# A change to a kernel

A Trainium2 kernel in raw Bass. Each change is traced through the code before it is run; then its result is given, and at the end why.

## The inputs

The reference program's inputs, by name, type and shape:

~~~text
L0_attn_u: float32 [4, 2048, 512]
L0_attn_W_omega: float32 [64, 512]
L0_attn_b_omega: float32 [64]
L0_attn_W_zeta: float32 [64, 512]
L0_attn_b_zeta: float32 [64]
L0_attn_W_B: float32 [128, 512]
L0_attn_b_B: float32 [128]
L0_attn_C: float32 [512, 128]
L0_attn_D_mat: float32 [512, 512]
L0_ffn_W_r: float32 [512, 512]
L0_ffn_W_k: float32 [512, 512]
L0_ffn_W_v: float32 [512, 512]
L0_ffn_mu_r: float32 [512]
L0_ffn_mu_k: float32 [512]
L0_c: float32 [4, 512]
L0_wmod: float32 [512, 3072]
~~~

## The kernel

This version passes the check below. Parts that the changes do not touch are left out, as marked.

~~~python
from contextlib import ExitStack
import numpy as np
import concourse.bass as bass
from concourse import mybir
F32 = mybir.dt.float32
F32R = mybir.dt.float32r
ALU = mybir.AluOpType
ACT = mybir.ActivationFunctionType
B, T, D, M = 4, 2048, 512, 64
P = 128
KC = D // P
CHUNK, UNIT, HALF = 512, 256, 256
CPB = T // CHUNK
UPB = T // UNIT
NCHUNK, NUNIT = B * CPB, B * UPB
TPU, TPC = UNIT // P, CHUNK // P
TOP = 4
DT, OMEGA_MIN, OMEGA_MAX, EPS, GATE_MIN = 0.01, 1e-4, 100.0, 1e-5, 0.25
EXP_CAP = 1e30
A_K, A_R, B_K, B_R, FIRST_K, FIRST_R, SHIFT, NTAB = 0, 4, 8, 12, 16, 20, 24, 28
STEP_ZETA, STEP_OMEGA, STEP_RECIPROCAL = 1, 3, 5
STEP_PREFIX = STEP_RECIPROCAL + 11 + 4 * (TOP - 1) + 5 * ((HALF >> TOP).bit_length() - 1)
STEP_ROOTS = STEP_PREFIX + 6
STEPS = STEP_ROOTS + 2 * (TOP - 1) + 5
EDGES = 2 + 3 * (UPB - 1)
def build(nc, d):
    ctx = ExitStack()
    with ctx:
        def sb(name, shape, dt=F32):
            return ctx.enter_context(nc.sbuf_tensor(name, shape, dt))
        def sem(name):
            return ctx.enter_context(nc.semaphore(name))
        proj = [sb(f"proj_{n}", [P, KC, 256], F32R) for n in ("hi", "lo")]
        wd = [sb(f"wd_{n}", [P, KC, D], F32R) for n in ("hi", "lo")]
        wc = [sb(f"wc_{n}", [P, D], F32R) for n in ("hi", "lo")]
        wk = [sb(f"wk_{n}", [P, KC, D], F32R) for n in ("hi", "lo")]
        wr = [sb(f"wr_{n}", [P, KC, D], F32R) for n in ("hi", "lo")]
        wv = [sb(f"wv_{n}", [P, KC, D], F32R) for n in ("hi", "lo")]
        ident = sb("ident", [P, P])
        scan_bias = sb("scan_bias", [P, 4])
        y_bias = sb("y_bias", [P, 1])
        mu = sb("mu", [P, 2, KC])
        one_minus_mu = sb("one_minus_mu", [P, 2, KC])
        silu_c = sb("silu_c", [P, KC, B])
        c_in = sb("c_in", [P, KC, B])
        tab_h = sb("tab_h", [P, B, 2 * KC])
        tab_m = sb("tab_m", [P, B, NTAB])
        cb1 = sb("cb1", [P, B, KC])
        cur_h = sb("cur_h", [P, 2 * KC])
        cur_m = sb("cur_m", [P, NTAB])
        gate_a = sb("gate_a", [P, D])
        gate_b = sb("gate_b", [P, D])
        minus_half = sb("minus_half", [P, TPC])
        x_in = sb("x_in", [P, TPC, D])
        gate_cols = sb("gate_cols", [P, 3, 2, B * D // P])
        sum1 = sb("sum1", [P, TPC])
        norm_bias1 = sb("norm_bias1", [P, TPC])
        neg_mean1 = sb("neg_mean1", [P, TPC])
        sq1 = sb("sq1", [P, TPC])
        var1 = sb("var1", [P, TPC])
        square_out1 = sb("square_out1", [P, 2, D], mybir.dt.bfloat16)
        square_out2 = sb("square_out2", [P, 2, D], mybir.dt.bfloat16)
        rstd1 = sb("rstd1", [P, TPC])
        h_full = sb("h_full", [P, KC, CHUNK])
        h = [[sb(f"h_{n}{i}", [P, KC, CHUNK], F32R) for n in ("hi", "lo")] for i in range(2)]
        x2 = sb("x2", [P, 4, TPU, D])
        sum2 = sb("sum2", [P, TPU])
        neg_mean2 = sb("neg_mean2", [P, TPU])
        sq2 = sb("sq2", [P, TPU])
        var2 = sb("var2", [P, TPU])
        rstd2 = sb("rstd2", [P, TPU])
        xn2 = sb("xn2", [P, TPU, D])
        last_n = sb("last_n", [P, KC])
        mix_full = sb("mix_full", [P, 2, KC, UNIT])
        mix = [mix_full[:, n] for n in range(2)]
        mixs = [[sb(f"mix_{n}_{w}", [P, KC, UNIT], F32R) for w in ("hi", "lo")] for n in "kr"]
        kk = sb("kk", [P, 2, 2 * UNIT])
        kks = [sb(f"kk_{m}", [P, KC, UNIT], F32R) for m in ("hi", "lo")]
        rt = sb("rt", [P, TPU, D])
        om_pos = sb("om_pos", [P, HALF])
        om_exp = sb("om_exp", [P, HALF])
        ze = sb("ze", [P, HALF])
        hh = sb("hh", [P, HALF])
        ee = sb("ee", [P, HALF])
        f0 = sb("f0", [P, 2, 2, HALF])
        tree = [None] + [sb(f"tree{l}", [P, 2, 3, HALF >> l]) for l in range(1, TOP + 1)]
        prefix = sb("prefix", [P, 2, 2, 3, HALF >> TOP])
        tmp0 = sb("tmp0", [P, 384])
        tmp1 = sb("tmp1", [P, 384])
        state = sb("state", [P, 3, HALF + 1])
        xs = sb("xs", [P, CHUNK])
        xss = [sb(f"xs_{m}", [P, CHUNK], F32R) for m in ("hi", "lo")]
        stage = [x2[:, 0:2].rearrange("p a t n -> p (a t) n"), x2[:, 2:4].rearrange("p a t n -> p (a t) n"),
                 mix_full[:, :].rearrange("p a k t -> p (a k t)").rearrange("p (k n) -> p k n", k=KC),
                 xs[:, :].unsqueeze(1)]
        def banks(name):
            return ctx.enter_context(nc.psum_tensor(name, [P, 2, 512], F32))
        ps_kr, ps_tv, ps_pt, ps_cd = banks("ps_kr"), banks("ps_tv"), banks("ps_pt"), banks("ps_cd")
        s_c = sem("s_c")
        s_const = sem("s_const")
        s_stage = [sem(f"s_stage{i}") for i in range(len(stage))]
        s_cut_hi, s_cut = sem("s_cut_hi"), sem("s_cut")
        s_mod = sem("s_mod")
        s_row = sem("s_row")
        s_cols = sem("s_cols")
        s_tab_h, s_tab_m = sem("s_tab_h"), sem("s_tab_m")
        s_gate_in = sem("s_gate_in")
        s_gate = sem("s_gate")
        s_prep = sem("s_prep")
        s_silu = sem("s_silu")
        s_rows = sem("s_rows")
        s_gate_a, s_gate_b = sem("s_gate_a"), sem("s_gate_b")
        s_pool_const = sem("s_pool_const")
        s_cur_h, s_cur_m = sem("s_cur_h"), sem("s_cur_m")
        s_xin = sem("s_xin")
        s_sum1 = sem("s_sum1")
        s_mean1 = sem("s_mean1")
        s_sq1 = sem("s_sq1")
        s_var1 = sem("s_var1")
        s_rstd1 = sem("s_rstd1")
        s_norm_bias1 = sem("s_norm_bias1")
        s_xn1 = sem("s_xn1")
        s_t1 = sem("s_t1")
        s_h = sem("s_h")
        s_h_hi, s_h_lo = sem("s_h_hi"), sem("s_h_lo")
        s_p = sem("s_p")
        s_pev = sem("s_pev")
        s_wexp = sem("s_wexp")
        s_softln = sem("s_softln")
        s_hh = sem("s_hh")
        s_y_bias = sem("s_y_bias")
        s_rec = sem("s_rec")
        s_xs = sem("s_xs")
        s_xs_hi, s_xs_lo = sem("s_xs_hi"), sem("s_xs_lo")
        s_x2in = [sem(f"s_x2in{r}") for r in range(4)]
        s_cd = sem("s_cd")
        s_gated = sem("s_gated")
        s_x2 = sem("s_x2")
        s_mean2, s_sq2, s_var2 = sem("s_mean2"), sem("s_sq2"), sem("s_var2")
        s_rstd2 = sem("s_rstd2")
        s_xn2 = sem("s_xn2")
        s_t2 = sem("s_t2")
        s_prev = sem("s_prev")
        s_edge = sem("s_edge")
        s_mix = sem("s_mix")
        s_mix_hi = [sem("s_mix_k_hi"), sem("s_mix_r_hi")]
        s_mix_lo = [sem("s_mix_k_lo"), sem("s_mix_r_lo")]
        s_k, s_r, s_v = sem("s_k"), sem("s_r"), sem("s_v")
        s_relu, s_kk = sem("s_relu"), sem("s_kk")
        s_kk_hi, s_kk_lo = sem("s_kk_hi"), sem("s_kk_lo")
        s_rt = sem("s_rt")
        s_rv = sem("s_rv")
        s_rvg = sem("s_rvg")
        s_out = sem("s_out")
        s_stored = sem("s_stored")
        x_rows = d["x"].rearrange("(q i p) n -> q p i n", p=P, i=TPC)
        x_units = d["x"].rearrange("(u i p) n -> u p i n", p=P, i=TPU)
        out_units = d["out"].rearrange("(u i p) n -> u p i n", p=P, i=TPU)
        rows = d["gate_rows"]
        rows_spread = rows.rearrange("g b (q n) -> g (b q) n", n=B * D // P)
        def mod_piece(v):
            return d["wmod"][:, v * D:(v + 1) * D].rearrange("(k p) n -> p k n", p=P)
        def weight_piece(name):
            return d[name].rearrange("(k p) n -> p k n", p=P)
        PIECES = {"sa": 0, "ca": 1, "proj": 2, "wc": 3, "wd": 0, "ga": 1, "sb": 2, "gb": 1, "wr": 0, "cb": 2,
                  "wv": 1, "wk": 2}
        MOD_PART = {"sa": 0, "ca": 1, "ga": 2, "sb": 3, "cb": 4, "gb": 5}
        MODS = [p for p in PIECES if p in MOD_PART]
        WEIGHTS = {"proj": proj, "wd": wd, "wc": wc, "wk": wk, "wr": wr, "wv": wv}
        CUTS = [p for p in PIECES if p in WEIGHTS]
        LANDED, FORMER, landed, owner = {}, {}, {}, {}
        for what, place in PIECES.items():
            landed[place] = landed.get(place, 0) + 16 * (3 if what == "proj" else 1)
            LANDED[what] = landed[place]
            FORMER[what] = owner.get(place)
            owner[place] = what
        def weight_views(what):
            hi, lo = WEIGHTS[what]
            src = stage[PIECES[what]]
            if what == "wc":
                return hi[:, :], lo[:, :], src[:, 0, :]
            return hi[:, :, :], lo[:, :, :], src[:, :, 0:hi.shape[2]]
        block = ctx.enter_context(nc.Block())
        @block.sync
        def _(sp):
            sp.dma_start(c_in[:, :, :], d["c"]).then_inc(s_c, 16)
            sp.dma_start(x_in[:, :, :], x_rows[0]).then_inc(s_xin, 16)
            for what, place in PIECES.items():
                former = FORMER[what]
# ... lines 190 to 199 left out
                elif what == "wc":
                    sp.dma_start(st[:, 0, :], d["wc"]).then_inc(s, 16)
                else:
                    sp.dma_start(st, weight_piece(what)).then_inc(s, 16)
                if what == "ca":
# ... lines 205 to 213 left out
                if what in ("ga", "wk"):
                    q = 1 if what == "ga" else 2
                    sp.wait_ge(s_t1, q * KC)
                    sp.dma_start(x_in[:, :, :], x_rows[q]).then_inc(s_xin, 16)
            sp.wait_ge(s_gate, 1)
            for g in range(2):
# ... lines 220 to 223 left out
            for u in range(3):
                sp.wait_ge(s_cut, CUTS.index("wr" if u < 2 else "wv") + 1)
                sp.dma_start(x2[:, u], x_units[u]).then_inc(s_x2in[u], 16)
            sp.wait_ge(s_t1, 3 * KC)
            sp.dma_start(x_in[:, :, :], x_rows[3]).then_inc(s_xin, 16)
            sp.sem_inc(s_stored, 16)
            for u in range(NUNIT):
# ... lines 231 to 237 left out
                if s % 2 == 1 and u // 2 + 4 < NCHUNK:
                    q = u // 2 + 4
                    sp.wait_ge(s_t1, q * KC)
                    sp.dma_start(x_in[:, :, :], x_rows[q]).then_inc(s_xin, 16)
                sp.wait_ge(s_out, u * TPU + 2 * TPU)
                sp.dma_start(out_units[u], x2[:, u % 4]).then_inc(s_stored, 16)
# ... lines 244 to 247 left out
        def _(pe):
            def product(out, act, weight, acc0=True, acc1=True):
                n = len(act[0])
                mm = None
                for a, w in ((0, 0), (0, 1), (1, 0)):
                    for k in range(n):
                        mm = pe.matmul(out, act[a][k], weight[w][k],
                                       start=acc0 and a == 0 and w == 0 and k == 0,
                                       stop=acc1 and a == 1 and k == n - 1)
                return mm
            def t1_blocks(q, ks):
                for k in ks:
                    for i in range(TPC):
                        mm = pe.transpose(ps_pt[:, k % 2, i * P:(i + 1) * P],
                                          x_in[:, i, k * P:(k + 1) * P], ident[:, :])
                    mm.then_inc(s_t1, 1)
            def projections(q):
                h_q = h[q % 2]
                pe.wait_ge(s_h, q * KC + KC)
                pe.wait_ge(s_h_hi, q * KC + KC)
                pe.wait_ge(s_h_lo, q * KC + KC)
                for m in range(2):
                    product(ps_pt[:, m, :],
                            [[proj[w][:, k, m * P:(m + 1) * P] for k in range(KC)] for w in range(2)],
                            [[h_q[w][:, k, :] for k in range(KC)] for w in range(2)]).then_inc(s_p, 1)
            def h_part(u, banks, tiles=range(TPU)):
                h_q, at = h[(u // 2) % 2], (u % 2) * UNIT
                for i in tiles:
                    t = slice(at + i * P, at + (i + 1) * P)
                    product(banks[:, i, :], [[h_q[w][:, k, t] for k in range(KC)] for w in range(2)],
                            [[wd[w][:, k, :] for k in range(KC)] for w in range(2)], acc1=False)
            def states_part(u, banks, tiles=range(TPU)):
                for i in tiles:
                    t = slice((u % 2) * UNIT + i * P, (u % 2) * UNIT + (i + 1) * P)
                    product(banks[:, i, :], [[xss[w][:, t]] for w in range(2)],
                            [[wc[w][:, :]] for w in range(2)], acc0=False).then_inc(s_cd, 1)
            def t2_blocks(u):
                pe.wait_ge(s_xn2, u * TPU + TPU)
                for k in range(KC):
                    for i in range(TPU):
                        at = (k % 2) * UNIT + i * P
                        mm = pe.transpose(ps_tv[:, k // 2, at:at + P], xn2[:, i, k * P:(k + 1) * P],
                                          ident[:, :])
                    mm.then_inc(s_t2, 1)
            def modulation(what):
                n = MODS.index(what)
                pe.wait_ge(s_stage[PIECES[what]], LANDED[what])
                if n >= 2:
                    pe.wait_ge(s_row, n - 1)
                w = stage[PIECES[what]]
                for k in range(KC):
                    mm = pe.matmul(ps_cd[0:B, n % 2, :], silu_c[:, k, :], w[:, k, :],
                                   start=(k == 0), stop=(k == KC - 1))
                mm.then_inc(s_mod, 1)
            def row_to_columns(what, n):
                pe.wait_ge(s_row, MODS.index(what) + 1)
                if n >= 2:
                    pe.wait_ge(s_tab_h, 1)
                for k in range(KC):
                    mm = pe.transpose(ps_tv[:, n % 2, k * B:(k + 1) * B], rt[0:B, n % 2, k * P:(k + 1) * P],
                                      ident[0:B, 0:B])
                mm.then_inc(s_cols, 1)
            def rest_transposed_in(q):
                for k in (2, 3):
                    pe.wait_ge(s_h, q * KC + k - 1)
                    t1_blocks(q, (k,))
# ... lines 314 to 316 left out
            pe.wait_ge(s_const, 48)
            pe.wait_ge(s_xn1, TPC)
            t1_blocks(0, (0, 1))
            row_to_columns("sa", 0)
# ... lines 321 to 330 left out
            pe.wait_ge(s_pev, 1)
            pe.wait_ge(s_xn1, 2 * TPC)
            t1_blocks(1, (0, 1))
            rest_transposed_in(1)
# ... lines 335 to 345 left out
            pe.wait_ge(s_pev, 2)
            pe.wait_ge(s_xn1, 3 * TPC)
            t1_blocks(2, (0, 1))
            rest_transposed_in(2)
            def k_product(u):
                pe.wait_ge(s_mix_hi[0], u * 2 + 2)
                pe.wait_ge(s_mix_lo[0], u * 2 + 2)
                pe.wait_ge(s_rt, u * TPU + TPU)
                for m in range(KC):
                    mm = product(ps_kr[:, m // 2, (m % 2) * UNIT:(m % 2 + 1) * UNIT],
                                 [[wk[w][:, k, m * P:(m + 1) * P] for k in range(KC)] for w in range(2)],
                                 [[mixs[0][w][:, k, :] for k in range(KC)] for w in range(2)])
                    if m % 2:
                        mm.then_inc(s_k, 1)
            def r_product(u):
                pe.wait_ge(s_mix_hi[1], u * 2 + 2)
                pe.wait_ge(s_mix_lo[1], u * 2 + 2)
                pe.wait_ge(s_relu, u * 2 + 2)
                for i in range(TPU):
                    product(ps_kr[:, i, :],
                            [[mixs[1][w][:, k, i * P:(i + 1) * P] for k in range(KC)] for w in range(2)],
                            [[wr[w][:, k, :] for k in range(KC)] for w in range(2)]).then_inc(s_r, 1)
            def v_product(u):
                pe.wait_ge(s_kk_hi, u * 2 + 2)
                pe.wait_ge(s_kk_lo, u * 2 + 2)
                if u + 1 < NUNIT:
                    pe.wait_ge(s_mix, u * 2 * KC + 4 * KC)
                else:
                    pe.wait_ge(s_rv, u * TPU + TPU)
                for i in range(TPU):
                    product(ps_tv[:, i, :],
                            [[kks[w][:, k, i * P:(i + 1) * P] for k in range(KC)] for w in range(2)],
                            [[wv[w][:, k, :] for k in range(KC)] for w in range(2)]).then_inc(s_v, 1)
            pe.wait_ge(s_cut, len(CUTS))
            pe.wait_ge(s_gated, 2 * TPU)
            for u in range(NUNIT):
# ... lines 382 to 386 left out
                if u % 2 == 0:
# ... lines 388 to 390 left out
                    if u + 2 < NUNIT:
# ... lines 392 to 395 left out
                        states_part(u + 2, ps_cd)
                else:
                    if u + 2 < NUNIT:
                        pe.wait_ge(s_gated, u * TPU + 2 * TPU)
                        h_part(u + 2, ps_cd)
                        states_part(u + 2, ps_cd)
                    if q + 3 < NCHUNK:
                        pe.wait_ge(s_xn1, q * TPC + 4 * TPC)
                        pe.wait_ge(s_pev, q + 3)
                        t1_blocks(q + 3, (0, 1))
# ... lines 406 to 410 left out
        def _(act):
            def sums1(q):
                act.wait_ge(s_xin, q * 16 + 16)
                for i in range(TPC):
                    act.activation(x_in[:, i, :], x_in[:, i, :], ACT.Identity, accum_out=sum1[:, i:i + 1])\
                       .then_inc(s_sum1, 1)
                act.wait_ge(s_sum1, q * TPC + TPC)
                act.activation(neg_mean1[:, :], sum1[:, :], ACT.Identity, scale=-1.0 / D).then_inc(s_mean1, 1)
            def squares(x, neg_mean, scratch, out, count, s_sq):
                for i in range(out.shape[1]):
                    if count + i >= 2:
                        act.wait_ge(s_sq, count + i - 1)
                    act.activation(scratch[:, i % 2, :], x[:, i, :], ACT.Square, bias=neg_mean[:, i:i + 1],
                                   accum_out=out[:, i:i + 1]).then_inc(s_sq, 1)
            def squares1(q):
                act.wait_ge(s_mean1, q + 1)
                squares(x_in, neg_mean1, square_out1, sq1, q * TPC, s_sq1)
            def statistics2(u):
                act.wait_ge(s_x2, u * TPU + TPU)
                act.activation(neg_mean2[:, :], sum2[:, :], ACT.Identity, scale=-1.0 / D).then_inc(s_mean2, 1)
                act.wait_ge(s_mean2, u + 1)
                squares(x2[:, u % 4], neg_mean2, square_out2, sq2, u * TPU, s_sq2)
            def normalise1(q):
                act.wait_ge(s_norm_bias1, q + 1)
                for i in range(TPC):
                    act.activation(x_in[:, i, :], x_in[:, i, :], ACT.Identity, bias=norm_bias1[:, i:i + 1],
                                   scale=rstd1[:, i:i + 1]).then_inc(s_xn1, 1)
            def h_blocks(q, ks):
                if q % CPB == 0:
                    act.wait_ge(s_cur_h, q // CPB + 1)
                if q:
                    act.wait_ge(s_h_lo, q * KC)
                for k in ks:
                    act.wait_ge(s_t1, q * KC + k + 1)
                    act.activation(h_full[:, k, :], ps_pt[:, k % 2, :], ACT.Identity,
                                   bias=cur_h[:, KC + k:KC + k + 1], scale=cur_h[:, k:k + 1]).then_inc(s_h, 1)
            def h_high(q, ks):
                if q >= 2:
                    act.wait_ge(s_cd, q * TPC - TPC)
                for k in ks:
                    act.wait_ge(s_h, q * KC + k + 1)
                    act.activation(h[q % 2][0][:, k, :], h_full[:, k, :], ACT.Identity).then_inc(s_h_hi, 1)
# ... lines 453 to 469 left out
            def softplus_parts(q):
                act.wait_ge(s_pev, q + 1)
                act.activation(om_exp[:, :], om_exp[:, :], ACT.Exp, scale=-1.0).then_inc(s_wexp, 1)
                act.wait_ge(s_wexp, q + 1)
                act.activation(om_exp[:, :], om_exp[:, :], ACT.Ln, bias=1.0).then_inc(s_softln, 1)
            def squared_angle(q):
                act.wait_ge(s_rec, q * STEPS + STEP_OMEGA)
                act.activation(hh[:, :], om_pos[:, :], ACT.Square, scale=DT).then_inc(s_hh, 1)
            def states_out(q):
# ... lines 479 to 486 left out
                if q:
                    act.wait_ge(s_cd, q * TPC)
                act.wait_ge(s_xs, q + 1)
                act.activation(xss[0][:, :], xs[:, :], ACT.Identity).then_inc(s_xs_hi, 1)
# ... lines 491 to 505 left out
            def mix_high(u, n):
                if u:
                    act.wait_ge((s_k, s_r)[n], u * 2)
                for j in range(2):
                    act.wait_ge(s_mix, u * 2 * KC + KC * j + 2 * n + 2)
                    act.activation(mixs[n][0][:, 2 * j:2 * j + 2, :], mix[n][:, 2 * j:2 * j + 2, :], ACT.Identity)\
                       .then_inc(s_mix_hi[n], 1)
            def relu(u):
                if u:
                    act.wait_ge(s_kk_lo, u * 2)
                for i in range(2):
                    act.wait_ge(s_k, u * 2 + i + 1)
                    act.activation(kk[:, i, :], ps_kr[:, i, :], ACT.Relu).then_inc(s_relu, 1)
            def relu_squared(u):
                for i in range(2):
                    act.wait_ge(s_relu, u * 2 + i + 1)
                    act.activation(kk[:, i, :], kk[:, i, :], ACT.Square).then_inc(s_kk, 1)
                if u:
                    act.wait_ge(s_v, u * TPU)
                for i in range(2):
                    act.wait_ge(s_kk, u * 2 + i + 1)
                    act.activation(kks[0][:, 2 * i:2 * i + 2, :], kk[:, i, :].rearrange("p (c t) -> p c t", c=2),
                                   ACT.Identity).then_inc(s_kk_hi, 1)
            def tanh(u):
                act.wait_ge(s_out, u * TPU + TPU)
                for i in range(TPU):
                    act.wait_ge(s_r, u * TPU + i + 1)
                    act.activation(rt[:, i, :], ps_kr[:, i, :], ACT.Tanh, scale=0.5).then_inc(s_rt, 1)
            def weight_high(what):
                act.wait_ge(s_stage[PIECES[what]], LANDED[what])
                hi, _, src = weight_views(what)
                act.activation(hi, src, ACT.Identity).then_inc(s_cut_hi, 1)
            def row_out(what, row):
                act.wait_ge(s_mod, MODS.index(what) + 1)
                act.activation(row, ps_cd[0:B, MODS.index(what) % 2, :], ACT.Identity).then_inc(s_row, 1)
            act.sem_inc(s_rt, TPU)
            act.wait_ge(s_c, 16)
            act.activation(silu_c[:, :, :], c_in[:, :, :], ACT.Exp, scale=-1.0).then_inc(s_silu, 1)
            sums1(0)
            squares1(0)
            act.wait_ge(s_const, 48)
            act.activation(y_bias[:, :], scan_bias[:, 3:4], ACT.Identity, scale=1.0 / DT).then_inc(s_y_bias, 1)
# ... lines 548 to 553 left out
            weight_high("wc")
            weight_high("wd")
            act.wait_ge(s_y_bias, 1)
            projections_out(0)
            softplus_parts(0)
            squared_angle(0)
            row_out("ga", xn2[0:B, 0, :])
            sums1(1)
            squares1(1)
            act.wait_ge(s_cols, 2)
            row_out("sb", rt[0:B, 0, :])
            row_out("gb", xn2[0:B, 1, :])
            normalise1(1)
            weight_high("wr")
            row_out("cb", rt[0:B, 1, :])
            h_blocks(1, range(KC))
            h_high(1, range(KC))
            weight_high("wv")
            weight_high("wk")
            sums1(2)
            states_out(0)
            squares1(2)
            projections_out(1)
            softplus_parts(1)
            squared_angle(1)
            statistics2(0)
            normalise1(2)
            act.wait_ge(s_cut, len(CUTS))
            shifted(0)
            mix_high(0, 0)
            h_blocks(2, (0, 1))
            mix_high(0, 1)
            act.wait_ge(s_xn2, TPU)
            statistics2(1)
            h_high(2, (0, 1))
            h_blocks(2, (2, 3))
            h_high(2, (2, 3))
            for u in range(NUNIT):
                q = u // 2
                next_mix, next_cd, next_t1 = u + 1 < NUNIT, u + 2 < NUNIT, q + 3 < NCHUNK
                relu(u)
                if next_mix:
                    shifted(u + 1)
                if u % 2 == 0:
                    relu_squared(u)
                    if next_mix:
                        mix_high(u + 1, 0)
                    if q + 2 < NCHUNK:
                        projections_out(q + 2)
                    if next_cd:
                        states_out(q + 1)
                    tanh(u)
                    if next_mix:
                        mix_high(u + 1, 1)
                    if q + 2 < NCHUNK:
                        softplus_parts(q + 2)
                    if next_t1:
                        sums1(q + 3)
                    if q + 2 < NCHUNK:
                        squared_angle(q + 2)
                    if next_cd:
                        statistics2(u + 2)
                    if next_t1:
                        squares1(q + 3)
                        normalise1(q + 3)
                else:
                    relu_squared(u)
                    if next_mix:
                        mix_high(u + 1, 0)
                    if next_t1:
                        h_blocks(q + 3, (0, 1))
                        h_high(q + 3, (0, 1))
                    if next_cd:
                        statistics2(u + 2)
                    if next_mix:
                        mix_high(u + 1, 1)
                    if next_t1:
                        h_blocks(q + 3, (2, 3))
                        h_high(q + 3, (2, 3))
                    tanh(u)
        @block.vector
        def _(dve):
            def low(out, full, high, s_low):
                dve.tensor_tensor(out, full, high.bitcast(F32), ALU.subtract).then_inc(s_low, 1)
            def h_low(q, ks):
                for k in ks:
                    dve.wait_ge(s_h_hi, q * KC + k + 1)
                    low(h[q % 2][1][:, k, :], h_full[:, k, :], h[q % 2][0][:, k, :], s_h_lo)
                    yield
            def states_low(q):
                dve.wait_ge(s_xs_hi, q + 1)
                low(xss[1][:, :], xs[:, :], xss[0][:, :], s_xs_lo)
                yield
            def mix_low(u, n):
                for j in range(2):
                    k = slice(2 * j, 2 * j + 2)
                    dve.wait_ge(s_mix_hi[n], u * 2 + j + 1)
                    low(mixs[n][1][:, k, :], mix[n][:, k, :], mixs[n][0][:, k, :], s_mix_lo[n])
                    yield
            def k_low(u):
                for i in range(2):
                    dve.wait_ge(s_kk_hi, u * 2 + i + 1)
                    k = slice(2 * i, 2 * i + 2)
                    low(kks[1][:, k, :], kk[:, i, :].rearrange("p (c t) -> p c t", c=2), kks[0][:, k, :], s_kk_lo)
                    yield
            def new_columns(b, table, cur, s_cur):
                dve.tensor_copy(cur[:, :], table[:, b, :]).then_inc(s_cur, 1)
            def mixes(u):
                b, s = u // UPB, u % UPB
                at = b * EDGES + (0 if s == 0 else 2 + 3 * (s - 1))
                n_edges = 2 if s == 0 else 3
                if s == 0:
                    dve.wait_ge(s_cur_m, b + 1)
                if u:
                    for n in range(2):
                        dve.wait_ge(s_mix_hi[n], u * 2)
                        dve.wait_ge(s_mix_lo[n], u * 2)
                cols = mix_full[:, :, :, 0]
                def both(at):
                    return cur_m[:, at:at + 2 * KC].rearrange("p (n k) -> p n k", n=2)
                if s == 0:
                    dve.tensor_copy(cols, both(FIRST_K)).then_inc(s_edge, 1)
                else:
                    dve.wait_ge(s_edge, at)
                    dve.tensor_tensor(cols, last_n[:, :].unsqueeze(1).broadcast_to([P, 2, KC]), both(B_K), ALU.mult)\
                       .then_inc(s_edge, 1)
                    yield
                    dve.wait_ge(s_edge, at + 1)
                    dve.tensor_tensor(cols, cols, cur_m[:, SHIFT:SHIFT + KC].unsqueeze(1).broadcast_to([P, 2, KC]),
                                      ALU.add).then_inc(s_edge, 1)
                yield
                dve.wait_ge(s_edge, at + n_edges - 1)
                for j in range(2):
                    dve.wait_ge(s_prev, u * 2 + j + 1)
                    if j == 1:
                        dve.tensor_copy(last_n[:, :],
                                        ps_tv[:, :, :].rearrange("p a (c t) -> p (a c) t", c=2)[:, :, UNIT - 1])\
                           .then_inc(s_edge, 1)
                        yield
                    for n, alpha in ((0, A_K), (1, A_R)):
                        for c in range(2):
                            k = 2 * j + c
                            dve.scalar_tensor_tensor(mix[n][:, k, :], ps_tv[:, j, c * UNIT:(c + 1) * UNIT],
                                                     cur_m[:, alpha + k:alpha + k + 1], mix[n][:, k, :],
                                                     ALU.mult, ALU.add).then_inc(s_mix, 1)
                            yield
            def residual(u, banks=ps_cd, gated=xn2):
                b, r = u // UPB, u % 4
                if u % UPB == 0:
                    dve.wait_ge(s_gate_a, b * 16 + 16)
                if gated is xn2 and u:
                    dve.wait_ge(s_t2, u * KC)
                for i in range(TPU):
                    dve.wait_ge(s_cd, u * TPU + i + 1)
                    dve.tensor_tensor(gated[:, i, :], banks[:, i, :], gate_a[:, :], ALU.mult).then_inc(s_gated, 1)
                    yield
                dve.wait_ge(s_x2in[r], u // 4 * 16 + 16)
                for i in range(TPU):
                    dve.wait_ge(s_gated, u * TPU + i + 1)
                    dve.scalar_tensor_tensor(x2[:, r, i, :], gated[:, i, :], 1.0, x2[:, r, i, :], ALU.mult, ALU.add,
                                             accum_out=sum2[:, i:i + 1]).then_inc(s_x2, 1)
                    yield
            def normalise2(u):
                dve.wait_ge(s_rstd2, u + 1)
                for i in range(TPU):
                    dve.tensor_scalar(xn2[:, i, :], x2[:, u % 4, i, :], neg_mean2[:, i:i + 1], rstd2[:, i:i + 1],
                                      ALU.add, ALU.mult).then_inc(s_xn2, 1)
                    yield
            def read_out(u):
                for i in range(TPU):
                    dve.wait_ge(s_v, u * TPU + i + 1)
                    dve.wait_ge(s_rt, u * TPU + TPU + i + 1)
                    dve.scalar_tensor_tensor(rt[:, i, :], rt[:, i, :], 1.0, ps_tv[:, i, :], ALU.add, ALU.mult)\
                       .then_inc(s_rv, 1)
                    yield
            def gated_out(u):
                if u % UPB == 0:
                    dve.wait_ge(s_gate_b, u // UPB * 16 + 16)
                for i in range(TPU):
                    dve.wait_ge(s_rv, u * TPU + TPU + i + 1)
                    dve.tensor_tensor(rt[:, i, :], rt[:, i, :], gate_b[:, :], ALU.mult).then_inc(s_rvg, 1)
                    yield
                for i in range(TPU):
                    dve.wait_ge(s_rvg, u * TPU + i + 1)
                    dve.tensor_tensor(x2[:, u % 4, i, :], x2[:, u % 4, i, :], rt[:, i, :], ALU.add).then_inc(s_out, 1)
                    yield
            def tmp(t, *shape):
                n = int(np.prod(shape))
                if len(shape) == 3:
                    return t[:, 0:n].rearrange("p (a b c) -> p a b c", a=shape[0], b=shape[1])
                return t[:, 0:n].rearrange("p (a b) -> p a b", a=shape[0])
            def recurrence(q):
                base, s, f = q * STEPS, q % CPB, f0[:, q % 2]
                def after(n):
                    dve.wait_ge(s_rec, base + n)
                dve.wait_ge(s_pev, q + 1)
                dve.tensor_scalar(ze[:, :], ze[:, :], EXP_CAP, 1.0, ALU.min, ALU.add).then_inc(s_rec, 1)
                yield
                dve.wait_ge(s_softln, q + 1)
                dve.tensor_tensor(om_pos[:, :], om_pos[:, :], om_exp[:, :], ALU.add).then_inc(s_rec, 1)
                yield
                after(2)
                dve.tensor_scalar(om_pos[:, :], om_pos[:, :], OMEGA_MIN, OMEGA_MAX, ALU.max, ALU.min)\
                   .then_inc(s_rec, 1)
                yield
                dve.wait_ge(s_hh, q + 1)
                after(STEP_ZETA)
                dve.scalar_tensor_tensor(ze[:, :], hh[:, :], 1.0, ze[:, :], ALU.add, ALU.mult).then_inc(s_rec, 1)
                yield
                after(STEP_RECIPROCAL - 1)
                dve.reciprocal(ee[:, :], ze[:, :]).then_inc(s_rec, 1)
                yield
                n, c = STEP_RECIPROCAL, HALF // 2
                e1, e2, h1, h2 = (a[:, i:HALF:2] for a in (ee, hh) for i in range(2))
                f1, f2 = f[:, :, 0:HALF:2], f[:, :, 1:HALF:2]
                m = tree[1]
                neg_e, hf, r = tmp0[:, 0:c], tmp0[:, c:2 * c], tmp(tmp1, 2, c)
                dve.tensor_tensor(m[:, 0, 1, :], h1, h2, ALU.add).then_inc(s_rec, 1)
                yield
                dve.tensor_tensor(hf, h2, f1[:, 1, :], ALU.mult).then_inc(s_rec, 1)
                yield
                dve.tensor_tensor(r[:, 1, :], f1[:, 0, :], f1[:, 1, :], ALU.add).then_inc(s_rec, 1)
                yield
                after(n)
                dve.scalar_tensor_tensor(neg_e, e1, -1.0, e2, ALU.mult, ALU.mult).then_inc(s_rec, 1)
                yield
                after(n + 2)
                dve.tensor_tensor(r[:, 0, :], f1[:, 0, :], hf, ALU.subtract).then_inc(s_rec, 1)
                yield
                after(n + 4)
                dve.scalar_tensor_tensor(m[:, 0, 0, :], h2, -1.0, neg_e, ALU.add, ALU.mult).then_inc(s_rec, 1)
                yield
                dve.scalar_tensor_tensor(m[:, 1, 1, :], h1, -1.0, neg_e, ALU.add, ALU.mult).then_inc(s_rec, 1)
                yield
                dve.tensor_scalar(m[:, 1, 0, :], neg_e, -2.0, None, ALU.mult).then_inc(s_rec, 1)
                yield
                dve.tensor_tensor(m[:, 0, 1, :], m[:, 0, 1, :], neg_e, ALU.mult).then_inc(s_rec, 1)
# ... lines 791 to 794 left out
                after(n + 10)
                dve.tensor_tensor(m[:, :, 2, :], r, f2, ALU.add).then_inc(s_rec, 1)
                yield
                n += 11
                for l in range(1, TOP):
# ... lines 800 to 808 left out
                    after(n + 2)
                    dve.tensor_tensor(tree[l + 1][:, :, :, :], t0, t1, ALU.add).then_inc(s_rec, 1)
                    yield
                    after(n + 3)
                    dve.tensor_tensor(tree[l + 1][:, :, 2, :], tree[l + 1][:, :, 2, :], second[:, :, 2, :],
                                      ALU.add).then_inc(s_rec, 1)
                    yield
                    n += 4
                cur, c, reach, turn = tree[TOP][:, :, :, :], HALF >> TOP, 1, 0
                while reach < c:
# ... lines 819 to 829 left out
                    after(n + 2)
                    dve.tensor_tensor(new[:, :, :, reach:c], t0, t1, ALU.add).then_inc(s_rec, 1)
                    yield
                    after(n + 4)
                    dve.tensor_tensor(new[:, :, 2, reach:c], new[:, :, 2, reach:c], second[:, :, 2, :], ALU.add)\
                       .then_inc(s_rec, 1)
                    yield
# ... lines 837 to 843 left out
                if s == 0:
                    dve.memset(state[lo, 0:2, 0], 0.0).then_inc(s_rec, 1)
                else:
                    dve.tensor_copy(state[lo, 0:2, 0], state[up, 0:2, HALF]).then_inc(s_rec, 1)
                yield
# ... lines 849 to 852 left out
                after(n + 2)
                dve.tensor_reduce(state[lo, 0:2, HALF], t[lo], mybir.AxisListType.X, ALU.add).then_inc(s_rec, 1)
                yield
                after(n + 3)
# ... lines 857 to 864 left out
                dve.tensor_reduce(state[:, 0:2, HALF // c:HALF + 1:HALF // c], t.rearrange("p i j c -> p i c j"),
                                  mybir.AxisListType.X, ALU.add).then_inc(s_rec, 1)
                yield
                n += 6
                assert n == STEP_ROOTS
                for l in range(TOP - 1, 0, -1):
# ... lines 871 to 878 left out
                    after(n + 1)
                    dve.tensor_reduce(to[:, 0:2], t.rearrange("p i j c -> p i c j"), mybir.AxisListType.X, ALU.add)\
                       .then_inc(s_rec, 1)
                    yield
# ... lines 883 to 888 left out
                yield
                dve.tensor_tensor(r[:, 1, :], frm[:, 0, :], frm[:, 1, :], ALU.add).then_inc(s_rec, 1)
                yield
                after(n + 1)
# ... lines 893 to 897 left out
                after(n + 4)
                dve.tensor_tensor(to[:, 0:2], r, f[:, :, 0:HALF:2], ALU.add).then_inc(s_rec, 1)
                yield
                assert n + 5 == STEPS
            def run(*steps):
                for g in steps:
                    for _ in g:
                        pass
            def take(steps, count):
                for _ in range(count):
                    next(steps, None)
            def beside(steps, main, per):
                for _ in main:
                    take(steps, per)
            prep = [0]
            def then(ins):
                prep[0] += 1
                ins.then_inc(s_prep, 1)
            def after_prep():
                dve.wait_ge(s_prep, prep[0])
            def columns(n, out, add):
                dve.wait_ge(s_cols, n + 1)
                src = ps_tv[:, n % 2, 0:KC * B].rearrange("p (k b) -> p b k", k=KC)
                return dve.tensor_scalar(out, src, add, None, ALU.add)
            def gates():
                g, sign, size = gate_cols[:, 0], gate_cols[:, 1], gate_cols[:, 2]
# ... lines 924 to 928 left out
                after_prep()
                then(dve.tensor_scalar(size, size, GATE_MIN, None, ALU.max))
                then(dve.tensor_scalar(sign[:, 0], sign[:, 0], -1.0, 1.0, ALU.add, ALU.mult))
                then(dve.tensor_scalar(sign[:, 1], sign[:, 1], -1.0, 0.5, ALU.add, ALU.mult))
                yield
                after_prep()
                dve.tensor_tensor(g, sign, size, ALU.mult).then_inc(s_gate, 1)
                yield
            def mixer_table():
                shift = tab_m[:, :, SHIFT:SHIFT + KC]
                then(dve.tensor_scalar(one_minus_mu[:, :, :], mu[:, :, :], -1.0, 1.0, ALU.mult, ALU.add))
                then(columns(2, shift, 0.0))
                then(columns(3, cb1[:, :, :], 1.0))
                yield
                after_prep()
                for at, a, col in ((A_R, cb1, mu[:, 0:1, :]), (A_K, cb1, mu[:, 1:2, :]),
                                   (B_R, cb1, one_minus_mu[:, 0:1, :]), (B_K, cb1, one_minus_mu[:, 1:2, :]),
                                   (FIRST_R, None, mu[:, 0:1, :]), (FIRST_K, None, mu[:, 1:2, :])):
                    src = shift if a is None else a[:, :, :]
                    then(dve.tensor_tensor(tab_m[:, :, at:at + KC], src, col.broadcast_to([P, B, KC]), ALU.mult))
                    yield
# ... lines 950 to 954 left out
            dve.sem_inc(s_rv, TPU)
            dve.sem_inc(s_out, TPU)
            dve.wait_ge(s_silu, 1)
            then(dve.tensor_scalar(silu_c[:, :, :], silu_c[:, :, :], EXP_CAP, 1.0, ALU.min, ALU.add))
            after_prep()
            then(dve.reciprocal(silu_c[:, :, :], silu_c[:, :, :]))
            after_prep()
            dve.tensor_tensor(silu_c[:, :, :], silu_c[:, :, :], c_in[:, :, :], ALU.mult).then_inc(s_silu, 1)
            dve.wait_ge(s_const, 48)
            then(columns(0, tab_h[:, :, KC:2 * KC], 0.0))
            columns(1, tab_h[:, :, 0:KC], 1.0).then_inc(s_tab_h, 1)
            after_prep()
            dve.wait_ge(s_tab_h, 1)
            new_columns(0, tab_h, cur_h, s_cur_h)
            run(h_low(0, range(KC)))
            rec, later = recurrence(0), recurrence(1)
            take(rec, 40)
            beside(rec, gates(), 3)
            run(rec)
            run(h_low(1, range(KC)))
            run(states_low(0))
            run(mixer_table(), residual(0))
            take(later, 8)
            run(normalise2(0))
            run(residual(1, ps_kr, rt))
            dve.wait_ge(s_cut, len(CUTS))
            beside(later, mixes(0), 1)
            run(mix_low(0, 0))
            take(later, 6)
            beside(later, normalise2(1), 2)
            run(mix_low(0, 1))
            take(later, 6)
            run(h_low(2, range(KC)))
            rec = later
            for u in range(NUNIT):
                q, b, s = u // 2, u // UPB, u % UPB
                next_mix, next_cd, next_t1 = u + 1 < NUNIT, u + 2 < NUNIT, q + 3 < NCHUNK
                if s + 1 == UPB and next_mix:
                    new_columns(b + 1, tab_m, cur_m, s_cur_m)
                if u % 2 == 0:
                    if u:
                        beside(rec, read_out(u - 1), 2)
                        beside(rec, gated_out(u - 1), 2)
                    if next_mix:
                        beside(rec, mixes(u + 1), 1)
                    beside(rec, k_low(u), 2)
                    run(rec)
                    rec = recurrence(q + 2) if q + 2 < NCHUNK else iter(())
                    if next_mix:
                        run(mix_low(u + 1, 0))
                    if next_cd:
                        run(states_low(q + 1))
                    take(rec, 1)
                    if next_mix:
                        run(mix_low(u + 1, 1))
                    take(rec, 2)
                    if next_cd:
                        run(residual(u + 2))
                        take(rec, 3)
                    beside(rec, read_out(u), 2)
                    if next_cd:
                        beside(rec, normalise2(u + 2), 1)
                else:
                    if s // 2 + 3 == CPB and next_t1:
                        new_columns(b + 1, tab_h, cur_h, s_cur_h)
                    beside(rec, gated_out(u - 1), 2)
                    if next_mix:
                        beside(rec, mixes(u + 1), 1)
                    if next_cd:
                        beside(rec, residual(u + 2), 1)
                    beside(rec, k_low(u), 1)
                    if next_mix:
                        run(mix_low(u + 1, 0))
                    if next_t1:
                        beside(rec, h_low(q + 3, (0, 1)), 1)
                    if next_mix:
                        run(mix_low(u + 1, 1))
                    if next_cd:
                        beside(rec, normalise2(u + 2), 1)
                    if next_t1:
                        beside(rec, h_low(q + 3, (2, 3)), 1)
            run(read_out(NUNIT - 1))
            run(gated_out(NUNIT - 1))
        @block.gpsimd
        def _(pool):
            def rstd_of(sq, var, rstd, index, s_sq, s_var, s_rstd):
                n = sq.shape[1]
                pool.wait_ge(s_sq, index * n + n)
                pool.tensor_scalar(var[:, :], sq[:, :], 1.0 / D, EPS, ALU.mult, ALU.add).then_inc(s_var, 1)
                pool.wait_ge(s_var, index + 1)
                pool.tensor_tensor(rstd[:, :], var[:, :], minus_half[:, 0:n], ALU.pow).then_inc(s_rstd, 1)
            def rstd1_of(q):
                rstd_of(sq1, var1, rstd1, q, s_sq1, s_var1, s_rstd1)
                pool.wait_ge(s_rstd1, q + 1)
                pool.tensor_tensor(norm_bias1[:, :], neg_mean1[:, :], rstd1[:, :], ALU.mult).then_inc(s_norm_bias1, 1)
            def rstd2_of(u):
                rstd_of(sq2, var2, rstd2, u, s_sq2, s_var2, s_rstd2)
            def weight_low(what):
                pool.wait_ge(s_cut_hi, CUTS.index(what) + 1)
                hi, lo, src = weight_views(what)
                pool.tensor_tensor(lo, src, hi.bitcast(F32), ALU.subtract).then_inc(s_cut, 1)
            pool.memset(minus_half[:, :], -0.5).then_inc(s_pool_const, 1)
            pool.wait_ge(s_pool_const, 1)
            rstd1_of(0)
            weight_low("proj")
            weight_low("wc")
            weight_low("wd")
            rstd1_of(1)
            weight_low("wr")
            weight_low("wv")
            weight_low("wk")
            rstd1_of(2)
            rstd2_of(0)
            rstd2_of(1)
            for u in range(NUNIT):
                q = u // 2
                if u + 2 < NUNIT:
                    rstd2_of(u + 2)
                if u % 2 == 0 and q + 3 < NCHUNK:
                    rstd1_of(q + 3)
def kernel(**inputs):
    import concourse.bacc as bacc
    from concourse.bass_utils import run_bass_kernel_spmd
    def a(name):
        return np.asarray(inputs["L0_" + name])
    def t(w):
        return np.ascontiguousarray(w.T)
    b_b = a("attn_b_B")
    arrays = {
        "x": a("attn_u").reshape(B * T, D),
        "c": np.ascontiguousarray(a("c").T.reshape(KC, P, B).transpose(1, 0, 2)),
        "ident": np.eye(P, dtype=np.float32),
        "scan_bias": np.ascontiguousarray(np.stack(
            [np.tile(v, 2) for v in (a("attn_b_omega"), a("attn_b_zeta"), b_b[:M], b_b[M:])], axis=1)),
        "mu": np.ascontiguousarray(np.stack(
            [a("ffn_mu_r").reshape(KC, P).T, a("ffn_mu_k").reshape(KC, P).T], axis=1)),
        "wmod": a("wmod"),
        "w_omega": t(a("attn_W_omega")), "w_zeta": t(a("attn_W_zeta")), "w_b": t(a("attn_W_B")),
        "wd": t(a("attn_D_mat")), "wc": t(a("attn_C")),
        "wk": t(a("ffn_W_k")), "wr": t(a("ffn_W_r")), "wv": t(a("ffn_W_v")),
    }
    arrays = {k: np.ascontiguousarray(v) for k, v in arrays.items()}
    nc = bacc.Bacc("TRN2", target_bir_lowering=False, num_devices=1, dynamic_dma_scratch_size=1024)
    dram = {k: nc.dram_tensor(f"in_{k}", v.shape, F32, kind="ExternalInput").ap() for k, v in arrays.items()}
    dram["gate_rows"] = nc.dram_tensor("gate_rows", [2, B, D], F32, kind="Internal").ap()
    dram["out"] = nc.dram_tensor("out", [B * T, D], F32, kind="ExternalOutput").ap()
    build(nc, dram)
    r = run_bass_kernel_spmd(nc, [{f"in_{k}": v for k, v in arrays.items()}], core_ids=[0])
    return np.asarray(r.results[0]["out"]).reshape(B, T, D)
~~~

## The check

Each version is built for the chip and then run in the instruction-level simulator with its race detector on. The run must end, and the outputs must be finite and agree with the reference within bounds. A version can fail by a data race, a semaphore race, a deadlock, NaN or inf, wrong values, a read of memory that it has not written, or a refusal by the build. The simulator fills memory that was never written with NaN and refuses most reads of bytes that still belong to an earlier tile.

## Change 1, to the kernel above

~~~diff
--- before.py
+++ after.py
@@ -57,6 +57,8 @@
         norm_bias1 = sb("norm_bias1", [P, TPC])
         neg_mean1 = sb("neg_mean1", [P, TPC])
         sq1 = sb("sq1", [P, TPC])
+        bn_parts = sb("bn_parts", [P, TPC, 6])
+        bn = sb("bn", [P, TPC, 2])
         var1 = sb("var1", [P, TPC])
         square_out1 = sb("square_out1", [P, 2, D], mybir.dt.bfloat16)
         square_out2 = sb("square_out2", [P, 2, D], mybir.dt.bfloat16)
@@ -119,6 +121,7 @@
         s_var1 = sem("s_var1")
         s_rstd1 = sem("s_rstd1")
         s_norm_bias1 = sem("s_norm_bias1")
+        s_bn = sem("s_bn")
         s_xn1 = sem("s_xn1")
         s_t1 = sem("s_t1")
         s_h = sem("s_h")
@@ -607,14 +610,11 @@
                         mix_high(u + 1, 1)
                     if q + 2 < NCHUNK:
                         softplus_parts(q + 2)
-                    if next_t1:
-                        sums1(q + 3)
                     if q + 2 < NCHUNK:
                         squared_angle(q + 2)
                     if next_cd:
                         statistics2(u + 2)
                     if next_t1:
-                        squares1(q + 3)
                         normalise1(q + 3)
                 else:
                     relu_squared(u)
@@ -726,6 +726,19 @@
                     dve.scalar_tensor_tensor(rt[:, i, :], rt[:, i, :], 1.0, ps_tv[:, i, :], ALU.add, ALU.mult)\
                        .then_inc(s_rv, 1)
                     yield
+            def statistics1(q):
+                dve.wait_ge(s_xin, q * 16 + 16)
+                dve.wait_ge(s_norm_bias1, q)
+                for i in range(TPC):
+                    dve.bn_stats(bn_parts[:, i, :], x_in[:, i, :]).then_inc(s_bn, 1)
+                    yield
+                for i in range(TPC):
+                    dve.wait_ge(s_bn, (q - 3) * TPC + i + 1)
+                    dve.bn_aggr(bn[:, i, :], bn_parts[:, i, :]).then_inc(s_sq1, 1)
+                    yield
+                dve.wait_ge(s_sq1, q * TPC + TPC)
+                dve.tensor_scalar(neg_mean1[:, :], bn[:, :, 0], -1.0, None, ALU.mult).then_inc(s_mean1, 1)
+                yield
             def gated_out(u):
                 if u % UPB == 0:
                     dve.wait_ge(s_gate_b, u // UPB * 16 + 16)
@@ -1008,6 +1021,8 @@
                     if next_mix:
                         run(mix_low(u + 1, 1))
                     take(rec, 2)
+                    if next_t1:
+                        run(statistics1(q + 3))
                     if next_cd:
                         run(residual(u + 2))
                         take(rec, 3)
@@ -1044,8 +1059,15 @@
                 pool.wait_ge(s_var, index + 1)
                 pool.tensor_tensor(rstd[:, :], var[:, :], minus_half[:, 0:n], ALU.pow).then_inc(s_rstd, 1)
             def rstd1_of(q):
-                rstd_of(sq1, var1, rstd1, q, s_sq1, s_var1, s_rstd1)
+                if q < 3:
+                    rstd_of(sq1, var1, rstd1, q, s_sq1, s_var1, s_rstd1)
+                else:
+                    pool.wait_ge(s_sq1, q * TPC + TPC)
+                    pool.tensor_scalar(var1[:, :], bn[:, :, 1], 1.0, EPS, ALU.mult, ALU.add).then_inc(s_var1, 1)
+                    pool.wait_ge(s_var1, q + 1)
+                    pool.tensor_tensor(rstd1[:, :], var1[:, :], minus_half[:, :], ALU.pow).then_inc(s_rstd1, 1)
                 pool.wait_ge(s_rstd1, q + 1)
+                pool.wait_ge(s_mean1, q + 1)
                 pool.tensor_tensor(norm_bias1[:, :], neg_mean1[:, :], rstd1[:, :], ALU.mult).then_inc(s_norm_bias1, 1)
             def rstd2_of(u):
                 rstd_of(sq2, var2, rstd2, u, s_sq2, s_var2, s_rstd2)
~~~

### Trace

1. The diff, hunk by hunk.
- SBUF: adds `bn_parts` [P,4,6] and `bn` [P,4,2], fp32.
- Semaphores: adds `s_bn`.
- ACT loop: drops `sums1(q + 3)` and `squares1(q + 3)` on even `u`. This touches `x_in`, `sum1`, `sq1`, `neg_mean1`, `s_sum1`, `s_mean1` and `s_sq1` for chunks 3..15.
- DVE: new generator `statistics1(q)` reads `x_in` and writes `bn_parts`, `bn` and `neg_mean1`. It increments `s_bn`, `s_sq1` and `s_mean1`.
- DVE loop: `run(statistics1(q + 3))` on even `u`, before `residual(u + 2)`.
- Pool: `rstd1_of` for q >= 3 reads `bn[:, :, 1]`. For every q it also waits on `s_mean1`.

2. Space. Weights take 77824 bytes per partition. `ident` through `cur_m` take 1508, and the gates 4096. `x_in`, `gate_cols` and the small statistics near them take about 8704, and the two square scratches 4096. `h_full` and `h` take 40960, and `x2`, `xn2` and neighbours 20536. `mix_full`, `mixs`, `kk`, `kks` and `rt` take 40960. The four HALF buffers and `f0` take 8192, `tree` 5760, `prefix` 768, the temporaries 3072, `state` 3084, and `xs` with `xss` 6144. The sum is about 225704. The Trainium skill's SBUF page gives 224 KiB = 229376 active bytes, and `dynamic_dma_scratch_size=1024` leaves 228352. Growth is 96 + 32 = 128 bytes against about 2600 free. Rounding small tensors up to 32 bytes costs a few hundred, so the space holds.

3. Operands. `bn_stats(bn_parts[:, i, :], x_in[:, i, :])` takes 512 fp32 elements and writes six. `bn_aggr` takes six and writes two. The code then uses column 0 as mean and column 1 as variance. All operands are in SBUF with 128 partitions from start 0. Pool reads `bn[:, :, 1]` as four fp32 at an 8-byte step, aligned and in SBUF. The Trainium skill does not say the length limit of `bn_stats`. One 2 KiB row per call is all that is asked, and no printed line contradicts its use.

4. Values. Old: `neg_mean1 = -sum/D`, and `var1 = sum((x-mean)^2)/D + EPS`. New: `bn[:, :, 0] * -1.0`, and `bn[:, :, 1] * 1.0 + EPS`. These agree if the aggregate variance divides by 512, as a batch-norm aggregate does. Even a divisor of 511 would move rstd by only about 0.1 percent. The removed `sums1` rewrote `x_in` by Identity, so losing it changes no data.

5. Same-engine hazards on DVE at q=3. Four `bn_stats` bring `s_bn` to 4. The waits are `(q - 3) * TPC + i + 1` = 1, 2, 3, 4. At q=4 they are 5..8, and at q=15 they are 49..52 after 12 earlier groups (48). Each aggregate thus waits for its own parts. Four aggregates take `s_sq1` from 12 to 16, and `dve.wait_ge(s_sq1, q * TPC + TPC)` asks 16 before reading `bn`. Read-after-write is covered.

6. Does the next chunk overwrite live data? `dve.wait_ge(s_norm_bias1, q)` needs Pool's product for chunk q-1. Pool reached it after `s_sq1 >= q*TPC` (all aggregates read `bn_parts`), after `s_rstd1 >= q` (the pow, after `var1`, after the read of `bn`), and after `s_mean1 >= q` (DVE's read of `bn` for the mean). The product itself is the last read of old `neg_mean1`. So `bn_parts`, `bn` and `neg_mean1` are free. At q=3 ACT's `squares1(2)` also read `neg_mean1`, and its completion is `s_sq1 >= 12`, which Pool awaited.

7. The removed ACT work had ordered Pool's overwrite of `rstd1` and `norm_bias1` behind `normalise1(q-1)` on ACT. Is that order lost? DVE waits `s_xin >= q*16+16`. SP issues that load after `s_t1 >= q*KC`. PE's transposes of chunk q-1 wait `s_xn1 >= q*TPC`, which is `normalise1(q-1)` complete. For q=3 the values are 64, 12 and 12. For q=4, `pe.wait_ge(s_xn1, q * TPC + 4 * TPC)` with loop q=0 asks 16. Pool's first write follows `s_sq1` from DVE, which follows `s_xin`. The chain closes the question.

8. `x_in`: for chunks 3 to 15 ACT no longer waits `s_xin` itself. `normalise1(q)` waits `s_norm_bias1 >= q+1`, behind Pool, behind every `bn_aggr`, behind every `bn_stats`, behind the load. So neither the DMA write nor DVE's read overlaps the in-place write. The next load follows the transposes, which follow normalise.

9. Two engines now increment `s_sq1` and `s_mean1`. ACT gives 12 and 3 for chunks 0..2. The first DVE increment follows `s_norm_bias1 >= 3`, which Pool raises only after `s_sq1 >= 12` and `s_mean1 >= 3`. ACT's own waits there reach at most `count + i - 1` = 10 and 3, and precede the increments that complete 12. No wait can be met by the other engine's early increment. `s_sum1` ends at 12, and its waits ask at most 12.

10. Could DVE block itself? At u=0, `statistics1(3)` needs `s_xin >= 64`. SP issues `x_rows[3]` before its unit loop, after `s_t1 >= 12`, which the PE prologue supplies. `rest_transposed_in(2)` needs `s_h` from `h_blocks(2, (0, 1))`, which needs `s_h_lo >= 8` from `h_low(1)`, already run. `s_norm_bias1 >= 3` comes from Pool's prologue call. Pool later waits in `rstd2_of(2)` for `residual(2)`, which follows on DVE. No cycle forms, since DVE does not wait for chunk 3's result there.

11. At u=2, `statistics1(4)` needs `s_norm_bias1 >= 4` and `s_xin >= 80`. Pool's `rstd1_of(3)` follows `rstd2_of(2)`, fed by `residual(2)` and ACT's `statistics2(2)` of u=0. SP issues `x_rows[4]` at u=1, before its wait for unit 1's output and after `s_out >= 4`, which DVE's `gated_out(0)` at u=1 meets. It also needs `s_t1 >= 16`. PE gets `s_xn1` = 16 and `s_pev` = 3 from ACT's u=0, and ACT's `h_blocks(3, (0, 1))` depends on `mix_high(2, 0)`, whose mixes DVE runs at u=1. All lie earlier than this wait.

12. Does the removed ACT block change `squared_angle(q + 2)`? It waits three recurrence steps, and `take(rec, 1)` and `take(rec, 2)` stand before `statistics1`. So ACT reaches `statistics2(u + 2)`, which waits only for DVE's following `residual`. No circle here.

13. Last trip: u=24, q=12, chunk 15. SP issued `x_rows[15]` at u=23 (23//2+4=15), before the unit-23 store wait. `s_norm_bias1 >= 15` comes from Pool at u=22. At u=26, `next_t1` is false on DVE, ACT and Pool alike. Parts of SP's loop (lines 231 to 237) are left out, so the batch-boundary gate loads are unseen. The printed x_in and output waits leave no cycle.

14. Forecast. No fault follows from the printed lines. The riskiest access is Pool's rewrite of `rstd1` while ACT may still normalise the former chunk. `dve.wait_ge(s_xin, q * 16 + 16)` closes it through `s_t1` and `s_xn1`. The remaining doubt is builder acceptance of `bn_stats` and the omitted SP lines. A pass is expected.

Verdict before the run: it passes the check (chance of passing: 86 in 100).

### Result

The version passed the check. It also gave the right result on a Trainium2 chip.

## Why change 1 passed

A near version failed with a data race:

~~~text
RaceCondition: Single-core race (core 0)
READ(x_in) without proper synchronization with prior op WRITE(x_in) that updates s_xin to 64, but this READ only waited on s_xin >= 48. The prior op is SDMA packets on HWDGE queue of SP (qSPDynamicHW) engines 0,1,2,3,4,5,6,7,8,9,10,11,12,13,14,15 (#32 on engine 0).
Prior Instruction I-102 :  SP DMACopy wait:S[s_t1]>=12 out=[dt.float32@x_in_set:[[2048, 128], [512, 4], [1, 512]]] in=[dt.float32@in_x_set+786432:[[512, 128], [65536, 4], [1, 512]]] queue=qSPDynamicHW mode=Copy oob_is_err=True cce_op=AluOpType.bypass single_packet=False ant_dge_precooked=True  update:S[s_xin]+=16
[cut]
~~~

From that version to this one:

~~~diff
--- before.py
+++ after.py
@@ -728,5 +728,5 @@
                     yield
             def statistics1(q):
-                dve.wait_ge(s_xin, q * 16)
+                dve.wait_ge(s_xin, q * 16 + 16)
                 dve.wait_ge(s_norm_bias1, q)
                 for i in range(TPC):
~~~

The change moves the statistics of chunks 3 to 15 from ACT to DVE and deletes `sums1(q + 3)`, whose `act.wait_ge(s_xin, q * 16 + 16)` held the first read of `x_in` behind its load. `statistics1` restores that order on the new engine with `dve.wait_ge(s_xin, q * 16 + 16)`. At q=3 this asks for 64, the value that the DMA of `x_rows[3]` reaches.

The near version waited for `q * 16` = 48, which the first three loads already supply. Its message names exactly this: the write by I-102 takes `s_xin` to 64, and the read of `x_in` waited only for 48. The source offset 786432 is 3 × 4 × 128 × 512, chunk 3. `dve.wait_ge(s_norm_bias1, q)` concerns chunk q-1 and does not cover the load.

The same full wait also carries reuse. SP issues the load after `s_t1 >= q*KC`. PE's transposes follow `s_xn1 >= q*TPC`, so `normalise1(q-1)` has finished with `rstd1` and `norm_bias1` before Pool rewrites them. The deciding rule, that a read must be ordered behind its load's completion, here by a wait for the load's full increment, comes from the message and from the Trainium skill's DMA page, where only the full 16 means that all the data has landed. The near version was not run on a chip, as far as shown.

The trace in hindsight. Steps 7 and 8 decide it: they follow the load, the statistics, Pool and `normalise1` through `s_xin`. Step 2 is false in two places. "The four HALF buffers and `f0` take 8192" should read five buffers (`om_pos`, `om_exp`, `ze`, `hh`, `ee`), 5120 + 4096 = 9216. "About 2600 free" is then wrong: the named tensors come to 226712, which leaves 1640 before the growth of 128. The space still holds. Steps 3 and 4 left the acceptance and the divisor of `bn_stats` and `bn_aggr` partly assumed; the pass and the chip result settle that they serve here. Steps 11 and 13 lean on left-out lines, the `s_pev` increments and part of SP's loop; the run shows no hang there.

To carry over. When a reader of a DMA-loaded buffer moves to another engine, check that its first read there waits for that load's full count, index × 16 + 16, and that the same chain still orders the rewrites which the removed work used to order.
